# Layer with selective scan, routed experts and a shared expert

A Trainium2 kernel in raw Bass, and a series of changes to it. Each change is traced through the code, then its result is given.

Stage one walks `NCH` = 4 chunks of 512 tokens, prepares the normalised tokens, scan operands and expert lists, and stores intermediates such as `xn_d`, `xt_d` and `sz_d` in DRAM. Stages two and three run `STEPS` = 32 steps, each pairing one channel tile of the scan with one pair of experts: Pool gathers token rows by indirect DMA, PE forms the projections and state sums in PSUM, ACT, DVE and Pool share the elementwise work, and Pool scatter-adds weighted expert rows into `moe`. The shared expert, the output projection and the residuals follow, with operands split into high and low parts for the matmuls. Each engine has its own program inside a block, and explicit counting semaphores order the engines and the DMAs.

## The inputs

The reference program's inputs, by name, type and shape:

~~~text
L0_attn_hidden_states: float32 [1, 2048, 512]
L0_attn_in_proj_w: float32 [2048, 512]
L0_attn_conv_w: float32 [1024, 4]
L0_attn_conv_b: float32 [1024]
L0_attn_x_proj_w: float32 [64, 1024]
L0_attn_dt_proj_w: float32 [1024, 32]
L0_attn_dt_proj_b: float32 [1024]
L0_attn_A: float32 [1024, 16]
L0_attn_D: float32 [1024]
L0_attn_out_proj_w: float32 [512, 1024]
L0_ffn_gate_w: float32 [64, 512]
L0_ffn_w_gate: float32 [64, 512, 352]
L0_ffn_w_up: float32 [64, 512, 352]
L0_ffn_w_down: float32 [64, 352, 512]
L0_ffn_sw_gate: float32 [512, 704]
L0_ffn_sw_up: float32 [512, 704]
L0_ffn_sw_down: float32 [704, 512]
~~~

## The kernel

This version passes the check below. Parts that the changes do not touch are left out, as marked.

~~~python
from contextlib import ExitStack
import concourse.bass as bass
from concourse import mybir
F32 = mybir.dt.float32
I32 = mybir.dt.int32
U32 = mybir.dt.uint32
F32R = mybir.dt.float32r
ALU = mybir.AluOpType
ACT = mybir.ActivationFunctionType
AX = mybir.AxisListType.X
P = 128
T, H = 2048, 512
KH = H // P
CH = 512
NCH = T // CH
TJ = CH // P
DI, NS, RANK, TAPS = 1024, 16, 32, 4
ND = DI // P
STEPS = NCH * ND
E, TOPK, CAP, I = 64, 6, 64, 352
NP = E // 2
ISH = 704
NI = (ISH + P - 1) // P
ITAIL = ISH - (NI - 1) * P
IK = [(0, 128), (128, 128), (256, 96)]
XS = H + E
ROWS = T + CAP
GS = 2
NG = NS // GS
EPS = 1e-5
HD = P // 2
NB = 4
DB = P // NB
NM = NS // NB
JD = 4
BTC = JD * NS
GATHER_AT, SCATTER_AT = 0, 4
DT_AT, GATE_AT, HH_AT = 1, 3, 5
WEIGHT_AT, SOFTPLUS_AT, SILU_AT, DT_COPY_AT, DIAG_AT = 2, 3, 4, 5, 6
X_LO_AT, X_HI_AT = 4, 5
NBUF = 4
assert NP == STEPS
def stage1(nc, io, keep):
    with ExitStack() as ctx:
        def sb(name, shape, dt=F32):
            return ctx.enter_context(nc.sbuf_tensor(name, shape, dt))
        def ps(name, shape):
            return ctx.enter_context(nc.psum_tensor(name, shape, F32))
        def sem(name):
            return ctx.enter_context(nc.semaphore(name))
# ... lines 51 to 76 left out
        with ExitStack() as own:
            eioi = own.enter_context(nc.sbuf_tensor("expert_iota_i", [P, TJ, E], I32))
# ... lines 79 to 88 left out
        V = sb("rank_candidates", [E, CAP + CH])
# ... lines 90 to 121 left out
        s_dve, s_halo = sem("vector_chain"), sem("halo_moved")
        s_dt0ps, s_z0, s_dt0, s_spread = sem("first_dt_in_psum"), sem("first_softplus_parts"), sem("first_dt_ready"), sem("first_dt_spread")
        s_lid, s_lps2, s_idx = sem("lists_ready"), sem("lists_in_psum"), sem("lists_stored")
        s_xTs, s_btps, s_bt = sem("xnT_stored"), sem("BT_in_psum"), sem("BT_ready")
        order = [("x", 0), ("x", 1)]
        for d in range(2, ND):
            order += [("x", d)] + ([("gate", d - 2)] if d - 2 < ND // 2 else [])
        order += [("gate", d) for d in range(ND // 2, ND)]
        w_cut = (0, ND // 2, ND + ND // 2, 2 * ND)
        RSTD_AT, RANKS_TURN, X_TURN, SEARCHES, PER_CHUNK = 12, 12, 12, CAP // 16, (T // P) // (NCH - 1)
        bank = {tile: n % 2 for n, tile in enumerate(order)}
        XT_CUT = 5
        xt_v = io["xt_d"][0:STEPS].rearrange("(c d) p t -> c p d t", d=ND)
        xn_v = io["xn_d"][0:T, :].rearrange("(c j p) h -> c p j h", p=P, j=TJ)
        block = ctx.enter_context(nc.Block())
        @block.sync
        def _(sp):
            def load_x(c):
                if c > 0:
                    sp.wait_ge(s_x, 16 * c)
                sp.dma_start(x[:, TJ * c:TJ * c + TJ, :], io["x"][c * CH:(c + 1) * CH, :].rearrange("(j p) h -> p j h", p=P)).then_inc(s_x, 16)
# ... lines 143 to 151 left out
            sp.wait_ge(s_z, 1)
            sp.dma_start(io["xn_d"][T:ROWS, :], zero[0:CAP, :]).then_inc(s_zd, 16)
            def clear_sums(n):
                rows = slice(n * P, (n + 1) * P)
                for a in range(2):
                    sp.dma_start(io["moe"][a * ROWS:(a + 1) * ROWS, :][rows, :], zero[:, 0:H]).then_inc(s_zd, 16)
            def store_gates(c, tiles):
                for d in tiles:
                    sp.wait_ge(s_sz, ND * c + d + 1)
                    sp.dma_start(io["sz_d"][ND * c + d], sz[:, d % 2, :]).then_inc(s_szs[d % 2], 16)
            for c in range(NCH):
                sp.wait_ge(s_xnT, c + 1)
                sp.dma_start(io["xnT_d"][c], xnT[:, :, :]).then_inc(s_xTs, 16)
                store_gates(c, range(1))
                sp.wait_ge(s_sc, c + 1)
                sp.dma_start(xn_v[c], xs[:, :, :]).then_inc(s_xns, 16)
                store_gates(c, range(1, ND // 2))
                if c == NCH - 1:
# ... lines 170 to 175 left out
                    for b in range(NB):
                        for p in range(NB):
                            sp.dma_start(dtr0[DB * p:DB * p + DB, b, :], zl0[DB * b:DB * b + DB, :]).then_inc(s_spread, 16)
                for h in range(2):
                    for d in (ND // 2 + 2 * h, ND // 2 + 2 * h + 1):
                        store_gates(c, range(d, d + 1))
                        if c == NCH - 1:
                            sp.wait_ge(s_wlo, 2 * ND * c + X_TURN)
                            for a in range(2 * (d - ND // 2), 2 * (d - ND // 2) + 2):
                                keep["load_C"](sp, 0, a)
                    own = slice(0, XT_CUT) if h == 0 else slice(XT_CUT, ND)
                    sp.wait_ge(s_xt, ND * c + own.stop)
                    sp.dma_start(xt_v[c][:, own, :], xt[:, own, :]).then_inc(s_xts, 16)
                sp.wait_ge(s_ssm, c + 1)
                for h in range(2):
                    own = slice(c * CH + h * CH // 2, c * CH + (h + 1) * CH // 2)
                    sp.dma_start(io["ts_d"][c][:, h * CH // 2:(h + 1) * CH // 2], ssm[E * h:E * h + RANK, :]).then_inc(s_bcs, 16)
                    sp.dma_start(io["bc_d"][:, own], ssm[E * h + RANK:E * h + E, :]).then_inc(s_bcs, 16)
                if c == NCH - 1:
                    sp.wait_ge(s_val, NCH)
# ... lines 196 to 211 left out
            for b in range(2):
                sp.wait_ge(s_szs[b], 16 * STEPS // 2)
            sp.wait_ge(s_zd, 16 * (1 + 2 * T // P))
            sp.wait_ge(s_xns, 16 * NCH)
            sp.wait_ge(s_xts, 32 * NCH)
# ... lines 217 to 219 left out
        def _(pool):
            pool.memset(zero[:, :], 0.0).then_inc(s_z, 1)
            pool.memset(ident[:, :], 0.0).then_inc(s_ident, 1)
            pool.memset(mhalf[:, :], -0.5).then_inc(s_const, 1)
            pool.wait_ge(s_ident, 1)
            pool.affine_select(out=ident[:, :], in_=ident[:, :], compare_op=ALU.not_equal, fill=1.0, base=0,
                               pattern=[[-1, P]], channel_multiplier=1).then_inc(s_ident, 1)
            pool.iota(eioi[:, :, :], [[0, TJ], [1, E]], base=0, channel_multiplier=0).then_inc(s_const, 1)
            pool.iota(tioi[:, :], [[-P, NCH * TJ]], base=T, channel_multiplier=-1).then_inc(s_const, 1)
            pool.iota(sioi[:, :], [[1, CAP]], base=0, channel_multiplier=0).then_inc(s_const, 1)
            pool.memset(BT[:, NCH * BTC:], 0.0).then_inc(keep["s_sel"], 1)
            pool.wait_ge(s_const, 1)
            pool.wait_ge(s_ident, 2)
            def rstds(c):
                pool.wait_ge(s_var, c + 1)
                pool.tensor_tensor(rstd[:, :], vare[:, :], mhalf[:, :], ALU.pow).then_inc(s_rstd, 1)
            def w_lo(c, n):
                half, d = order[n]
                tile = d if half == "x" else ND + d
                pool.wait_ge(s_whi, 2 * ND * c + (n + 1))
                pool.tensor_tensor(wp[1][:, n % 2, :], win[:, tile, :], wp[0][:, n % 2, :], ALU.subtract).then_inc(s_wlo, 1)
            def x_lo(c):
                pool.wait_ge(s_xhi, c + 1)
                pool.tensor_tensor(xp[1][:, c % 2, :, :], xnT[:, :, :], xp[0][:, c % 2, :, :], ALU.subtract).then_inc(s_xlo, 1)
            def first_diagonals(k):
                pool.wait_ge(s_bt, 1)
                pool.wait_ge(s_xn, 2 * TJ)
                pool.tensor_tensor(diag[:, k, :].rearrange("p (a r) -> p a r", a=ND), sel[:, :].unsqueeze(1).to_broadcast([P, ND, HD]),
                                   BT[:, k * ND:k * ND + ND].unsqueeze(2).to_broadcast([P, ND, HD]), ALU.mult).then_inc(keep["s_diag"], 1)
            def first_dt():
                pool.wait_ge(s_z0, 4)
                pool.tensor_tensor(zl0, r0, zl0, ALU.add).then_inc(s_dt0, 1)
                pool.wait_ge(tile_in.s_xa, 32)
                pool.wait_ge(s_dt0, 1)
                by_row = "p (i j r) -> p i j r"
                pool.tensor_tensor(dtx[:, :].rearrange("p (j i r) -> p i j r", i=2, j=JD), zl0.rearrange(by_row, i=2, j=JD),
                                   tile_in.xa[:, 0, :].rearrange(by_row, i=2, j=JD), ALU.mult).then_inc(s_dt0, 1)
            rstds(0)
            pool.tensor_tensor(sel[:, :], ident[:, 0:P // 2], ident[:, P // 2:P], ALU.add).then_inc(keep["s_sel"], 1)
            pool.wait_ge(keep["s_sel"], 2)
            pool.tensor_tensor(sel4[:, :], sel[:, 0:DB], sel[:, DB:HD], ALU.add).then_inc(keep["s_sel"], 1)
            for c in range(NCH):
                for n in range(2 * ND):
                    w_lo(c, n)
                    if c < NCH - 1 and n == RSTD_AT:
                        rstds(c + 1)
                    if c == NCH - 1 and n == 1:
                        first_dt()
                    if c == NCH - 1 and 2 <= n < 2 + ND:
                        first_diagonals(n - 2)
                if c < NCH - 1:
                    x_lo(c + 1)
            pool.wait_ge(s_zd, 16 * (1 + 2 * T // P))
            for a in range(2):
                pool.dma_start(io["moe"][a * ROWS + T:(a + 1) * ROWS, :], io["moe"][a * ROWS:a * ROWS + CAP, :]).then_inc(keep["s_sc"], 16)
                pool.wait_ge(keep["s_sc"], 16 * a + 16)
        @block.vector
        def _(dve):
            dve.memset(xr[:, :, CH:CH + TAPS - 1], 0.0).then_inc(s_conv, ND)
            dve.memset(V[:, :], 0.0).then_inc(s_dve, 1)
            dve.wait_ge(s_const, 4)
            dve.tensor_copy(eio[:, :, :], eioi[:, :, :]).then_inc(s_dve, 1)
            dve.tensor_copy(tio[:, :], tioi[:, :]).then_inc(s_dve, 1)
            dve.tensor_copy(sio[:, :], sioi[:, :]).then_inc(s_dve, 1)
            done = [4]
            def chain(ins):
                done[0] += 1
                return ins.then_inc(s_dve, 1)
            def settled():
                dve.wait_ge(s_dve, done[0])
# ... lines 290 to 305 left out
            def conv(c, d):
                for k in range(TAPS - 1):
# ... lines 308 to 311 left out
                    ins = dve.scalar_tensor_tensor(xt[:, d, :], xr[:, d, k:k + CH], cw[:, d, k:k + 1],
                                                   xt[:, d, :], ALU.mult, ALU.add)
                    ins.then_inc(s_conv, 1) if k == TAPS - 2 else chain(ins)
            def softmax_shift(c):
                dve.wait_ge(s_lg, 2 * c + 2)
# ... lines 317 to 319 left out
            def scores(c):
# ... lines 321 to 324 left out
                settled()
                dve.tensor_tensor(xs[:, :, H:XS], ex[:, :, :], rs[:, :].unsqueeze(2).to_broadcast([P, TJ, E]), ALU.mult).then_inc(s_sc, 1)
                dve.wait_ge(s_sc, c + 1)
                for j in range(TJ):
                    chain(dve.max(m8[:, j, :], xs[:, j, H:XS]))
# ... lines 330 to 432 left out
            def silu(c, d):
                act.wait_ge(s_conv, ND * c + (ND + d + 1))
                act.activation(xt[:, d, :], xt[:, d, :], ACT.Silu).then_inc(s_xt, 1)
# ... lines 436 to 446 left out
            def take_BT(c):
                act.wait_ge(s_btps, c + 1)
                act.activation(BT[:, c * BTC:c * BTC + BTC].rearrange("p (j n) -> p j n", j=JD),
                               pT[:, 0, 0:JD * E].rearrange("p (j e) -> p j e", j=JD)[:, :, RANK:RANK + NS], ACT.Copy).then_inc(s_bt, 1)
# ... lines 451 to 513 left out
        def _(pe):
# ... lines 515 to 571 left out
            for c in range(NCH):
# ... lines 573 to 591 left out
                if c == NCH - 2:
                    pe.wait_ge(tile_in.s_wdt, 32)
                    pe.wait_ge(s_xhi, NCH)
                    pe.matmul(pT[:, 1, :], tile_in.wdt[:, :], tile_in.ts[:, :], start=True, stop=True).then_inc(s_dt0ps, 1)
            turn_BC(NCH - 1)
            pe.wait_ge(s_sz, ND * NCH)
            pe.wait_ge(s_lid, 4)
            pe.transpose(pL_gather, lid2[:, :], ident[0:NP, 0:NP])
            pe.transpose(pL_scatter, lid2s[:, :], ident[0:NP, 0:NP]).then_inc(s_lps2, 1)
def stages2and3(nc, io, keep):
    with ExitStack() as ctx:
        def sb(name, shape, dt=F32):
            return ctx.enter_context(nc.sbuf_tensor(name, shape, dt))
        def ps(name, shape):
            return ctx.enter_context(nc.psum_tensor(name, shape, F32))
        def sem(name):
            return ctx.enter_context(nc.semaphore(name))
# ... lines 609 to 621 left out
        with ExitStack() as own:
            dtr1 = own.enter_context(nc.sbuf_tensor("dt_blocks_odd", [P, NB, CH], F32))
            dA = own.enter_context(nc.sbuf_tensor("dA", [P, NBUF, GS, CH], F32))
# ... lines 625 to 632 left out
        hh = sb("expert_h", [P, I])
        wsc = sb("score_of_slot", [P, STEPS + 2])
        gi = sb("gather_rows", [P, 2], I32)
        pB = ps("p_dBx", [P, 2, GS * CH])
        pY = ps("p_y", [P, CH])
        pG, pU = ps("p_g", [P, CH]), ps("p_u", [P, CH])
        pM = ps("p_dt", [P, CH])
        s_wd = sem("w_down_loaded")
        s_xg = sem("tokens_gathered")
        s_gi, s_si = sem("gather_rows_set"), sem("scatter_rows_set")
        s_dtps, s_za, s_zr, s_ze, s_zl, s_dt, s_dtc = (
            sem("dt_in_psum"), sem("dt_abs_ready"), sem("dt_relu_ready"), sem("dt_exp_ready"), sem("dt_ln_ready"),
            sem("dt_ready"), sem("dt_copied"))
        s_dtr = [sem(f"dt_block{b}_loaded") for b in range(NB)]
        s_dtx, s_dxTps, s_dxT = sem("dtx_ready"), sem("dtxT_in_psum"), [sem(f"dtxT_ready{h}") for h in range(2)]
        s_bps, s_dA, s_scan, s_hc, s_sum, s_cry = (sem("dBx_in_psum"), sem("dA_ready"), sem("scan_done"), sem("hc_ready"),
                                                   sem("hc_summed"), sem("carry_saved"))
        s_se, s_hg = sem("sigmoid_parts"), sem("silu_g_ready")
        s_xTps, s_xT, s_gps, s_ups, s_sg, s_hh, s_hTps, s_hT, s_yps, s_yo = (
# ... lines 652 to 656 left out
        CLEARED = 7
# ... lines 658 to 661 left out
        gc = hb[:, :, :, :].rearrange("p q s t -> p (q s) t")
        wo = hc[0].rearrange("p b s t -> p (b s) t")
        swd = wd[:, :, :, :].rearrange("p a m h -> p (a m) h")
        ma, mb = rows2[:, 0:TJ, :], rows2[:, TJ:2 * TJ, :]
        res = gb
        pGs, pUs = ([pB[:, b, n * CH:(n + 1) * CH] for b in range(2)] for n in range(2))
        pO = [pY, pG, pU, pM]
        rows = [min(P, ISH - m * P) for m in range(NI)]
        NK = ND + NI
        tiles = [(gc[:, d, :], wo[:, d, :], P) for d in range(ND)] + [(hs[0:n, m, :], swd[0:n, m, :], n) for m, n in enumerate(rows)]
        def w_parts(part, m, a):
            return wparts[m % 2][:, 2 * part + a, :, 0:rows[m]]
        def k_parts(part, k, a):
            return kparts[0:tiles[k][2], 4 * part + 2 * (k % 2) + a, :]
        s_w3, s_xT3 = keep["s_w3"], keep["s_xT3"]
        s_wo, s_swd, s_gc, s_xc = sem("w_out_loaded"), sem("shared_down_loaded"), sem("gated_loaded"), sem("residuals_loaded")
        s_gu, s_sgs, s_hs, s_o = sem("shared_gu_in_psum"), sem("shared_silu_ready"), sem("shared_h_ready"), sem("out_in_psum")
        s_xhi, s_xlo = sem("x_hi_ready"), sem("x_lo_ready")
        s_whi, s_wlo = sem("shared_w_hi_ready"), sem("shared_w_lo_ready")
        s_khi, s_klo, s_kused = sem("out_hi_ready"), sem("out_lo_ready"), sem("out_parts_used")
        s_p1, s_base, s_res, s_st = sem("residual_part"), sem("residual_ready"), sem("out_ready"), [sem(f"out_stored{b}") for b in range(2)]
        tok = "(c j p) h -> c p j h"
        x_v = io["x"].rearrange(tok, p=P, j=TJ)
# ... lines 685 to 689 left out
        def _(sp):
            sp.sem_inc(s_gst, 32)
            sp.sem_inc(s_sz, 16)
            def load_wd(i):
                for m, (at, k) in enumerate(IK):
                    sp.dma_start(wd[0:k, :, m, :], io["w_down"][i][:, at:at + k, :].rearrange("a p h -> p a h")).then_inc(s_wd, 16)
            def spread_dt(n):
                sp.wait_ge(s_dtc, n + 1)
                for b in range(NB):
                    for p in range(NB):
                        sp.dma_start(dtr[n % 2][DB * p:DB * p + DB, b, :], dts[DB * b:DB * b + DB, :]).then_inc(s_dtr[b], 16)
            for b in range(NB):
                sp.sem_inc(s_dtr[b], 16 * NB)
            load_wd(0)
            for i in range(STEPS):
# ... lines 705 to 708 left out
                else:
                    sp.sem_inc(s_wdt, 32)
                sp.wait_ge(s_gps, i + 2)
                if i + 1 < STEPS:
                    tile_in.load_gate(sp, i + 1)
                else:
                    sp.dma_start(wg[:, :, :, :].rearrange("p a k i -> p (a k i)"), io["sw_gate"]).then_inc(s_w3[0], 16)
                sp.wait_ge(s_hc, NG * ND * c + 5)
                if c + 1 < NCH:
# ... lines 718 to 720 left out
                if i + 1 < STEPS:
                    sp.wait_ge(s_dA, NG * i + 1)
                    spread_dt(i + 1)
                sp.wait_ge(s_g, i + 1)
                sp.dma_start(sz[:, :], io["sz_d"][i]).then_inc(s_sz, 16)
                sp.dma_start(io["g_d"][i], gb[:, 1 - i % 2, :]).then_inc(s_gst, 16)
                sp.wait_ge(s_ups, i + 2)
                if i + 1 < STEPS:
                    tile_in.load_up(sp, i + 1)
                else:
                    sp.dma_start(wu[:, :, :, :].rearrange("p a k i -> p (a k i)"), io["sw_up"]).then_inc(s_w3[1], 16)
                sp.wait_ge(s_sum, 2 * i + 3)
                if i + 2 < STEPS:
# ... lines 734 to 738 left out
                if i + 1 == STEPS:
                    sp.dma_start(wo, io["w_out"]).then_inc(s_wo, 16)
            sp.wait_ge(s_hc, NG * STEPS + 4)
            sp.wait_ge(s_gst, 16 * (STEPS + 2))
            sp.dma_start(gc, g_v[0]).then_inc(s_gc, 16)
            sp.wait_ge(s_g, STEPS + 1)
            sp.dma_start(io["g_d"][STEPS], gb[:, 1, :]).then_inc(s_gst, 16)
            sp.wait_ge(s_yps, STEPS + 2)
            for m, n in enumerate(rows):
                sp.dma_start(swd[0:n, m, :], io["sw_down"][m * P:m * P + n, :]).then_inc(s_swd, 16)
            for c in range(1, NCH):
                load_xT(sp, c)
            sp.wait_ge(s_gst, 16 * (STEPS + 3))
            for b in range(NB):
                sp.wait_ge(s_dtr[b], 16 * NB * STEPS)
            sp.wait_ge(s_sc, 16 * (STEPS + 4))
            for b in range(2):
                sp.sem_inc(s_st[b], 16)
            def residual_inputs(c):
# ... lines 758 to 763 left out
            def store_out(c):
                for j in range(TJ):
                    sp.wait_ge(s_res, TJ * c + (j + 2))
                    sp.dma_start(out_v[c][j], res[:, j % 2, :]).then_inc(s_st[j % 2], 16)
            residual_inputs(0)
            store_out(0)
            for c in range(1, NCH):
                sp.wait_ge(s_kused, NK * c + 2)
                sp.dma_start(gc, g_v[c]).then_inc(s_gc, 16)
                residual_inputs(c)
                store_out(c)
# ... lines 775 to 777 left out
        def _(pool):
            def gather_rows(n, u):
                pool.tensor_copy(gi[:, u:u + 1], gidx[:, n:n + 1] if isinstance(n, int) else gidx[:, bass.ds(n, 1)]).then_inc(s_gi, 1)
            def gather(n, u):
                pool.wait_ge(s_gi, n + 1)
                pool.sem_inc(s_past, 1)
                pool.indirect_dma_start(xg[:, :], None, io["xn_d"],
                                        bass.IndirectOffsetOnAxis(ap=gi[:, u:u + 1].bitcast(U32), axis=0)).then_inc(s_xg, 16)
            def scatter_rows(n, u):
                pool.wait_ge(s_sc, 16 * n + 16)
                pool.tensor_copy(si[:, u:u + 1], sidx[:, n - 1:n] if isinstance(n, int) else sidx[:, bass.ds(n - 1, 1)]).then_inc(s_si, 1)
            def scatter(n, u):
                pool.wait_ge(s_yo, n + 1)
                pool.wait_ge(s_sc, 16 * n + 32)
                pool.wait_ge(s_si, n + 1)
                pool.sem_inc(s_past, 1)
                pool.indirect_dma_start(io["moe"], bass.IndirectOffsetOnAxis(ap=si[:, u:u + 1].bitcast(U32), axis=0),
                                        yo[:, u, :], None, compute_op=ALU.add).then_inc(s_sc, 16)
            gather_rows(0, 0)
            gather(0, 0)
            for t in (hh[:, :], wsc[:, :], sz):
                pool.memset(t, 0.0).then_inc(s_c0, 1)
            pool.iota(si[:, :], [[0, 2]], base=T, channel_multiplier=1).then_inc(s_si, 1)
            with pool.Fori(0, NCH // 2) as cc:
                for cp in range(2):
                    c = 2 * cc + cp
                    with pool.Fori(0, ND // 2) as j:
                        for u in range(2):
                            i = ND * c + (2 * j + u)
                            pool.wait_ge(s_C, 32 * ND * c + 32 * ND)
                            for g in range(NG):
                                m, b, q = g // NB, g % NB, g % NBUF
                                if g == GATHER_AT:
                                    gather_rows(i + 1, 1 - u)
                                if g == SCATTER_AT:
                                    scatter_rows(i + 1, 1 - u)
                                pool.wait_ge(s_sum, 2 * i + (m + 1))
                                pool.wait_ge(s_scan, NG * i + (g + 5))
                                pool.tensor_tensor(hc[m][:, b, :, :], hb[:, q, :, :],
                                                   Cb[:, NM * cp + GS * m:NM * cp + GS * m + GS, :], ALU.mult).then_inc(s_hc, 1)
                                if g == GATHER_AT:
                                    pool.wait_ge(s_xT, i + 1)
                                    gather(i + 1, 1 - u)
                                if g == SCATTER_AT:
                                    scatter(i, u)
            scatter(STEPS, 0)
            scatter_rows(STEPS + 1, 1)
            scatter(STEPS + 1, 1)
            pool.sem_inc(s_base, 1)
            with pool.Fori(0, NCH) as c:
                pool.wait_ge(s_xc, 48 * c + 48)
                pool.wait_ge(s_gu, NI * c + 1)
                for j in range(TJ):
                    pool.tensor_tensor(ma[:, j, :], ma[:, j, :], mb[:, j, :], ALU.add).then_inc(s_p1, 1)
                for j in range(TJ):
                    pool.wait_ge(s_p1, TJ * c + (j + 1))
                    own = xc[:, bass.ds(TJ * c + j, 1), :].rearrange("p a h -> p (a h)")
                    ins = pool.tensor_tensor(own, own, ma[:, j, :], ALU.add)
                ins.then_inc(s_base, 1)
        @block.vector
        def _(dve):
# ... lines 839 to 842 left out
            def next_dt(n):
                dve.wait_ge(s_zl, n + 1)
                dve.tensor_tensor(pM[:, :], pM[:, :], zl, ALU.add).then_inc(s_dt, 1)
# ... lines 846 to 851 left out
            def gate(n, u):
                dve.wait_ge(s_gst, 16 * n + 16)
                dve.wait_ge(s_sz, 16 * n + 16)
                dve.wait_ge(s_sum, 2 * n + 2)
                dve.tensor_tensor(gb[:, u, :], pY[:, :], sz, ALU.mult).then_inc(s_g, 1)
            for s_first in (s_dt, s_dtx):
                dve.sem_inc(s_first, 1)
# ... lines 859 to 896 left out
            def w_lo(tile, m):
                for a, w in enumerate(shared):
                    dve.wait_ge(s_whi, 2 * tile + (a + 1))
                    dve.tensor_tensor(w_parts(1, m, a), w[:, :, m * P:m * P + rows[m]], w_parts(0, m, a), ALU.subtract).then_inc(s_wlo, 1)
            def k_lo(c, k):
                for a, src in enumerate(tiles[k][:2]):
                    dve.wait_ge(s_khi, 2 * NK * c + (2 * k + a + 1))
                    dve.tensor_tensor(k_parts(1, k, a), src, k_parts(0, k, a), ALU.subtract).then_inc(s_klo, 1)
            def x_lo(c, k):
                dve.wait_ge(s_xhi, KH * c + KH)
                dve.tensor_tensor(xp[1][:, k, :], xT[:, bass.ds(KH * c + k, 1), :].rearrange("p a t -> p (a t)"), xp[0][:, k, :],
                                  ALU.subtract).then_inc(s_xlo, 1)
# ... lines 909 to 935 left out
        def _(act):
# ... lines 937 to 946 left out
            def softplus_log(n):
                act.wait_ge(s_zr, n + 1)
                act.wait_ge(s_ze, n + 1)
                act.activation(zl, zl, ACT.Ln, bias=1.0).then_inc(s_zl, 1)
# ... lines 951 to 956 left out
            def x_times_D(u, d):
                act.activation(xD, xa[:, u, :], ACT.Copy, scale=d).then_inc(s_xD, 1)
            def take_dtxT(n, part, used):
                act.wait_ge(s_dxTps, n + 1)
                if used is not None:
                    act.wait_ge(s_bps, used)
                own = slice(part * HD, part * HD + HD)
                act.activation(dtxT.rearrange("p (j d) -> p j d", j=JD)[:, :, own],
                               pM[:, :].rearrange("p (j d) -> p j d", j=JD)[:, :, own], ACT.Copy).then_inc(s_dxT[part], 1)
            def weight_outputs(n, u):
                col = wsc[:, n:n + 1] if isinstance(n, int) else wsc[:, bass.ds(n, 1)]
                act.wait_ge(s_yps, n + 1)
                act.wait_ge(s_sc, 16 * n + 16)
                act.activation(yo[:, u, :], pG[:, :], ACT.Copy, scale=col).then_inc(s_yo, 1)
            def take_hT(n):
                act.wait_ge(s_hTps, n + 1)
                act.activation(rows2[:, 7, 0:len(IK) * P], pU[:, 0:len(IK) * P], ACT.Copy).then_inc(s_hT, 1)
            for s_first in (s_za, s_zr, s_ze, s_zl, s_dtc):
                act.sem_inc(s_first, 1)
            take_dtxT(0, 0, None)
            act.wait_ge(s_c0, CLEARED)
            def steps(c, cp, j):
                    for u in range(2):
                        i = ND * c + (2 * j + u)
                        d = 2 * j + u
                        for g in range(NG):
                            q, b = g % NBUF, g % NB
                            row, at = (i + (ND - 1), g + NG - NBUF) if g < NBUF else (i + ND, g - NBUF)
                            act.wait_ge(s_scan, NG * i + (g + 1))
                            act.activation(carry[:, bass.ds(row, 1), GS * at:GS * at + GS].rearrange("p a b -> p (a b)"),
                                           hb[:, q, :, CH - 1], ACT.Copy).then_inc(s_cry, 1)
                            if g < NB:
                                act.wait_ge(s_dtr[g], 16 * NB * i + 16 * NB)
                            for s in range(GS):
                                ins = act.activation(dA[:, q, s, :], dtr[u][:, b, :], ACT.Exp,
                                                     scale=A[:, bass.ds(d, 1), GS * g + s:GS * g + s + 1].rearrange("p a b -> p (a b)"))
                            ins.then_inc(s_dA, 1)
                            if g == 0:
                                act.wait_ge(s_sum, 2 * i + 1)
                                act.wait_ge(s_xa, 16 * i + 16)
                                x_times_D(u, Dp[:, bass.ds(d, 1)])
                            if g == 1:
                                take_dtxT(i, 1, NG * i + 1)
                            if g == WEIGHT_AT:
                                weight_outputs(i, u)
                                act.wait_ge(s_xTps, i + 1)
                                for a in range(2):
                                    r = slice(CAP * a, CAP * a + CAP)
                                    act.activation(wsc[r, bass.ds(i + 2, 1)], xg[r, bass.ds(i + (H + NP * a), 1)], ACT.Copy)
                                act.activation(rows2[:, 6, :], pU[:, :], ACT.Copy).then_inc(s_xT, 1)
                            if g == SOFTPLUS_AT:
                                softplus_parts(i + 1, d + 1)
                                softplus_log(i + 1)
                            if g == DT_COPY_AT:
                                take_dt(i + 1, 16 * NB * i + 16 * NB)
                            if g == SILU_AT:
                                act.wait_ge(s_gps, i + 2)
                                act.activation(sg[:, :], pG[:, 0:I], ACT.Exp, scale=-1.0).then_inc(s_se, 1)
                            if g == SILU_AT + 1:
                                take_hT(i)
                                act.wait_ge(s_se, 2 * i + 1)
                                act.activation(sg[:, :], sg[:, :], ACT.Ln, bias=1.0).then_inc(s_se, 1)
                                act.wait_ge(s_se, 2 * i + 2)
                                act.activation(sg[:, :], sg[:, :], ACT.Exp, scale=-1.0).then_inc(s_sg, 1)
                            if g == DIAG_AT and c == NCH - 1 and u == 1:
                                act.wait_ge(s_xT3, 16)
                                act.wait_ge(s_bps, NG * ND * c + 1)
                                act.activation(xp[0][:, bass.ds(j, 1), :], xT[:, bass.ds(j, 1), :], ACT.Copy).then_inc(s_xhi, 1)
                            if g == DIAG_AT and c < NCH - 1:
                                for a in range(ND):
                                    ins = act.activation(
                                        diag[:, bass.ds(d + ND * (1 - cp), 1), a * HD:a * HD + HD].rearrange("p x r -> p (x r)"), sel[:, :],
                                        ACT.Copy, scale=BT[:, bass.ds(BTC * c + (BTC + ND * d + a), 1)])
                                ins.then_inc(s_diag, 1)
                            if g == NG - 1:
                                take_dtxT(i + 1, 0, NG * i + 7)
# ... lines 1033 to 1035 left out
            def w_hi(m, a):
                act.activation(w_parts(0, m, a), shared[a][:, :, m * P:m * P + rows[m]], ACT.Copy).then_inc(s_whi, 1)
            def silu(c, m):
                act.wait_ge(s_gu, NI * c + (m + 1))
                act.wait_ge(s_hs, NI * c + (m + 1))
                act.activation(sgs[0:rows[m], m % 2, :], pGs[m % 2][0:rows[m], :], ACT.Silu).then_inc(s_sgs, 1)
# ... lines 1042 to 1053 left out
            def x_hi(c):
                act.wait_ge(s_xT3, 16 * NCH)
                act.activation(xp[0], xT[:, bass.ds(KH * c, KH), :], ACT.Copy).then_inc(s_xhi, KH)
# ... lines 1057 to 1085 left out
        def _(pe):
# ... lines 1087 to 1090 left out
            pe.wait_ge(keep["s_sel"], 3)
            def dt_proj(n):
                pe.wait_ge(s_wdt, 32 * n + 32)
                pe.matmul(pM[:, :], wdt[:, :], ts[:, :], start=True, stop=True).then_inc(s_dtps, 1)
            def tokens_T(n):
                pe.wait_ge(s_xg, 16 * n + 16)
                xgk = xg[:, 0:H].rearrange("s (p k) -> s k p", k=KH)
                for k in range(KH):
                    ins = pe.transpose(pU[:, k * P:(k + 1) * P], xgk[:, k, :], ident[:, :])
                ins.then_inc(s_xTps, 1)
            def dtx_T(n):
                pe.wait_ge(s_dtx, n + 1)
                pe.wait_ge(s_dtc, n + 1)
                for j in range(JD):
                    ins = pe.transpose(pM[:, j * P:(j + 1) * P], dtx[:, j * P:(j + 1) * P], ident[:, :])
                ins.then_inc(s_dxTps, 1)
            def gate_or_up(pX, w, ks, s_done):
                for k in ks:
                    for a in range(2):
                        r = slice(CAP * a, CAP * a + CAP)
                        ins = pe.matmul(pX[r, 0:I], xgT[:, k, r], w[:, a, k, :], start=k == 0, stop=k == KH - 1)
                if KH - 1 in ks:
                    ins.then_inc(s_done, 1)
            def transpose_h(n):
                pe.wait_ge(s_hh, n + 1)
                for m, (at, k) in enumerate(IK):
                    ins = pe.transpose(pU[0:k, m * P:(m + 1) * P], hh[:, at:at + k], ident[:, :])
                ins.then_inc(s_hTps, 1)
            def down(n):
                pe.wait_ge(s_hT, n + 1)
                pe.wait_ge(s_wd, 16 * len(IK) * (n + 1))
                for m, (at, k) in enumerate(IK):
                    for a in range(2):
                        r = slice(CAP * a, CAP * a + CAP)
                        ins = pe.matmul(pG[r, :], hT[0:k, m, r], wd[0:k, a, m, :], start=m == 0, stop=m == len(IK) - 1)
                ins.then_inc(s_yps, 1)
            def dBx(i, cp, g):
                pe.wait_ge(s_scan, NG * i + (g + 3))
                pe.sem_inc(s_past, 1)
                m, b = g // NB, g % NB
                out = pB[:, g % 2, :].rearrange("p (i j r s) -> p i j s r", i=2, j=JD, s=GS)
                for j in range(JD):
                    for half in range(2):
                        k = slice(HD * half, HD * half + HD)
                        for p in range(NB):
                            at = (p % 2 * NM + GS * m) * HD
                            ins = pe.matmul(out[DB * p:DB * p + DB, half, j, :, :], dtxT[k, j * P + DB * b:j * P + DB * b + DB],
                                            diag[k, ND * cp + 2 * j + p // 2, at:at + GS * HD].rearrange("k (s r) -> k s r", s=GS),
                                            start=True, stop=True)
                ins.then_inc(s_bps, 1)
            def skip(i):
                pe.wait_ge(s_g, i + 1)
                pe.wait_ge(s_xD, i + 1)
                for b in range(NB):
                    own = slice(DB * b, DB * b + DB)
                    pe.matmul(pY[own, :], ident[:, own], xD, start=True, stop=False, skip_group_check=True)
            def sum_states(i, m, steps_ago):
                pe.wait_ge(s_hc, NG * i + (NB * m + 8 - NG * steps_ago))
                for s in range(GS):
                    for b in range(NB):
                        ins = pe.matmul(pY[DB * b:DB * b + DB, :], sel4[:, :], hc[m][:, b, s, :],
                                        start=False, stop=m == 1 and s == GS - 1, skip_group_check=True)
                ins.then_inc(s_sum, 1)
            pe.sem_inc(s_dtps, 1)
            dtx_T(0)
            pe.wait_ge(s_c0, CLEARED)
            for c in range(NCH):
                cp = c % 2
                with pe.Fori(0, ND) as d:
                    i = ND * c + d
                    pe.wait_ge(s_diag, ND * c + ND)
                    pe.wait_ge(s_dxT[0], i + 1)
                    dBx(i, cp, 0)
                    pe.wait_ge(s_hh, i + 1)
                    tokens_T(i)
                    pe.wait_ge(s_dxT[1], i + 1)
                    dt_proj(i + 1)
                    dBx(i, cp, 1)
                    pe.wait_ge(s_xT, i + 1)
                    pe.wait_ge(s_yo, i + 1)
                    pe.wait_ge(s_wg, 16 * i + 16)
                    gate_or_up(pG, wg, range(KH), s_gps)
                    dBx(i, cp, 2)
                    sum_states(i, 1, 1)
                    transpose_h(i)
                    dBx(i, cp, 3)
                    pe.wait_ge(s_hT, i + 1)
                    pe.wait_ge(s_wu, 16 * i + 16)
                    gate_or_up(pU, wu, range(KH // 2), s_ups)
                    dBx(i, cp, 4)
                    gate_or_up(pU, wu, range(KH // 2, KH), s_ups)
                    dtx_T(i + 1)
                    dBx(i, cp, 5)
                    skip(i)
                    dBx(i, cp, 6)
                    sum_states(i, 0, 0)
                    dBx(i, cp, 7)
                    pe.wait_ge(s_hg, i + 1)
                    down(i)
            pe.sem_inc(s_kused, 2)
            def shared_tile(c, m):
                n = rows[m]
                pe.wait_ge(s_hs, NI * c + (m + 1))
                for a, pX in enumerate((pGs, pUs)):
                    pe.wait_ge(s_wlo, 2 * NI * c + (2 * m + a + 1))
                    pe.sem_inc(s_past, 1)
                    parts = [(w, x, k) for w, x in ((1, 0), (0, 1), (0, 0)) for k in range(KH)]
                    for at, (w, x, k) in enumerate(parts):
                        ins = pe.matmul(pX[m % 2][0:n, :], w_parts(w, m, a)[:, k, :], xp[x][:, k, :],
                                        start=at == 0, stop=at == len(parts) - 1)
                ins.then_inc(s_gu, 1)
# ... lines 1202 to 1219 left out
            shared_tile(0, 1)
            pe.wait_ge(s_yo, STEPS + 1)
            down(STEPS)
            for m in range(2, NI):
                shared_tile(0, m)
            pe.wait_ge(s_g, STEPS + 1)
            pe.wait_ge(s_yo, STEPS + 2)
            pe.wait_ge(s_dxT[0], STEPS + 1)
            out_tiles(0)
            with pe.Fori(1, NCH) as c:
# ... lines 1230 to 1234 left out
class TileInputs:
    def __init__(self, nc, io, ctx):
        sb = lambda name, shape: ctx.enter_context(nc.sbuf_tensor(name, shape, F32))
# ... lines 1238 to 1243 left out
        self.s_wg = ctx.enter_context(nc.semaphore("w_gate_loaded"))
        self.s_wu = ctx.enter_context(nc.semaphore("w_up_loaded"))
        self.s_xa = ctx.enter_context(nc.semaphore("xt_for_dtx_loaded"))
        self.s_wdt = ctx.enter_context(nc.semaphore("dt_operands_loaded"))
    def load_xa(self, sp, i):
        sp.dma_start(self.xa[:, i % 2, :], self.io["xt_d"][i]).then_inc(self.s_xa, 16)
    def load_gate(self, sp, i):
        sp.dma_start(self.wg[:, :, :, :], self.io["w_gate"].rearrange("n a (p k) i -> n p a k i", k=KH)[i]).then_inc(self.s_wg, 16)
    def load_up(self, sp, i):
        sp.dma_start(self.wu[:, :, :, :], self.io["w_up"].rearrange("n a (p k) i -> n p a k i", k=KH)[i]).then_inc(self.s_wu, 16)
    def load_dt(self, sp, i):
        sp.dma_start(self.wdt[:, :], self.io["w_dt"][i % ND]).then_inc(self.s_wdt, 16)
        sp.dma_start(self.ts[:, :], self.io["ts_d"][i // ND]).then_inc(self.s_wdt, 16)
def layer_kernel(nc, io):
    with ExitStack() as ctx:
        sb = lambda name, shape, dt=F32: ctx.enter_context(nc.sbuf_tensor(name, shape, dt))
        sem = lambda name: ctx.enter_context(nc.semaphore(name))
        with ExitStack() as own:
            dtr0 = own.enter_context(nc.sbuf_tensor("dt_blocks_even", [P, NB, CH], F32))
            diag = own.enter_context(nc.sbuf_tensor("B_diagonals", [P, 2 * ND, CH], F32))
# ... lines 1264 to 1298 left out
        def load_xT(sp, c):
            sp.dma_start(keep["C"][:, KH * c:KH * c + KH, :], io["xnT_d"][c]).then_inc(keep["s_xT3"], 16)
        keep.update(load_C=load_C, load_xT=load_xT)
        with ExitStack() as first:
            keep["ssm"] = first.enter_context(nc.sbuf_tensor("x_proj_out", [2 * E, CH // 2], F32))
# ... lines 1304 to 1310 left out
def kernel(**inputs):
# ... lines 1312 to 1341 left out
    io = {k: nc.dram_tensor(f"in_{k}", a.shape, F32, kind="ExternalInput").ap() for k, a in arrays.items()}
    for name, shape in (("xn_d", (ROWS, XS)), ("moe", (2 * ROWS, H)), ("xt_d", (STEPS, P, CH)), ("sz_d", (STEPS, P, CH)),
                        ("g_d", (STEPS + 1, P, CH)), ("bc_d", (2 * NS, T)), ("ts_d", (NCH, RANK, CH)),
                        ("xnT_d", (NCH, P, KH, CH))):
        io[name] = nc.dram_tensor(name, shape, F32, kind="Internal").ap()
    io["out"] = nc.dram_tensor("out", (T, H), F32, kind="ExternalOutput").ap()
# ... lines 1348 to 1351 left out
~~~

## The check

Each version is built for the chip and then run in the instruction-level simulator with its race detector on. The run must end, and the outputs must be finite and agree with the reference within bounds. A version can fail by a data race (a PSUM bank conflict among them), a semaphore race, a deadlock, NaN or inf, wrong values, a read of memory that it has not written, or a refusal by the build. The simulator fills memory that was never written with NaN and refuses most reads of bytes that still belong to an earlier tile.

## Change 1, to the kernel above

~~~diff
--- before.py
+++ after.py
@@ -639,6 +639,7 @@
         pM = ps("p_dt", [P, CH])
         s_wd = sem("w_down_loaded")
         s_xg = sem("tokens_gathered")
+        s_yz = sem("zero_rows_set")
         s_gi, s_si = sem("gather_rows_set"), sem("scatter_rows_set")
         s_dtps, s_za, s_zr, s_ze, s_zl, s_dt, s_dtc = (
             sem("dt_in_psum"), sem("dt_abs_ready"), sem("dt_relu_ready"), sem("dt_exp_ready"), sem("dt_ln_ready"),
@@ -797,7 +798,11 @@
             gather(0, 0)
             for t in (hh[:, :], wsc[:, :], sz):
                 pool.memset(t, 0.0).then_inc(s_c0, 1)
+            pool.memset(yo[:, :, :], 0.0).then_inc(s_yz, 1)
             pool.iota(si[:, :], [[0, 2]], base=T, channel_multiplier=1).then_inc(s_si, 1)
+            pool.wait_ge(s_yz, 1)
+            for a in range(2):
+                pool.dma_start(io["moe"][a * ROWS + T:(a + 1) * ROWS, :], yo[0:CAP, 0, :]).then_inc(s_sc, 16)
             with pool.Fori(0, NCH // 2) as cc:
                 for cp in range(2):
                     c = 2 * cc + cp
@@ -975,6 +980,7 @@
                 act.sem_inc(s_first, 1)
             take_dtxT(0, 0, None)
             act.wait_ge(s_c0, CLEARED)
+            act.wait_ge(s_sc, 32)
             def steps(c, cp, j):
                     for u in range(2):
                         i = ND * c + (2 * j + u)
@@ -1154,39 +1160,40 @@
             pe.sem_inc(s_dtps, 1)
             dtx_T(0)
             pe.wait_ge(s_c0, CLEARED)
-            for c in range(NCH):
-                cp = c % 2
-                with pe.Fori(0, ND) as d:
-                    i = ND * c + d
-                    pe.wait_ge(s_diag, ND * c + ND)
-                    pe.wait_ge(s_dxT[0], i + 1)
-                    dBx(i, cp, 0)
-                    pe.wait_ge(s_hh, i + 1)
-                    tokens_T(i)
-                    pe.wait_ge(s_dxT[1], i + 1)
-                    dt_proj(i + 1)
-                    dBx(i, cp, 1)
-                    pe.wait_ge(s_xT, i + 1)
-                    pe.wait_ge(s_yo, i + 1)
-                    pe.wait_ge(s_wg, 16 * i + 16)
-                    gate_or_up(pG, wg, range(KH), s_gps)
-                    dBx(i, cp, 2)
-                    sum_states(i, 1, 1)
-                    transpose_h(i)
-                    dBx(i, cp, 3)
-                    pe.wait_ge(s_hT, i + 1)
-                    pe.wait_ge(s_wu, 16 * i + 16)
-                    gate_or_up(pU, wu, range(KH // 2), s_ups)
-                    dBx(i, cp, 4)
-                    gate_or_up(pU, wu, range(KH // 2, KH), s_ups)
-                    dtx_T(i + 1)
-                    dBx(i, cp, 5)
-                    skip(i)
-                    dBx(i, cp, 6)
-                    sum_states(i, 0, 0)
-                    dBx(i, cp, 7)
-                    pe.wait_ge(s_hg, i + 1)
-                    down(i)
+            with pe.Fori(0, NCH // 2) as cc:
+                for cp in range(2):
+                    c = 2 * cc + cp
+                    with pe.Fori(0, ND) as d:
+                        i = ND * c + d
+                        pe.wait_ge(s_diag, ND * c + ND)
+                        pe.wait_ge(s_dxT[0], i + 1)
+                        dBx(i, cp, 0)
+                        pe.wait_ge(s_hh, i + 1)
+                        tokens_T(i)
+                        pe.wait_ge(s_dxT[1], i + 1)
+                        dt_proj(i + 1)
+                        dBx(i, cp, 1)
+                        pe.wait_ge(s_xT, i + 1)
+                        pe.wait_ge(s_yo, i + 1)
+                        pe.wait_ge(s_wg, 16 * i + 16)
+                        gate_or_up(pG, wg, range(KH), s_gps)
+                        dBx(i, cp, 2)
+                        sum_states(i, 1, 1)
+                        transpose_h(i)
+                        dBx(i, cp, 3)
+                        pe.wait_ge(s_hT, i + 1)
+                        pe.wait_ge(s_wu, 16 * i + 16)
+                        gate_or_up(pU, wu, range(KH // 2), s_ups)
+                        dBx(i, cp, 4)
+                        gate_or_up(pU, wu, range(KH // 2, KH), s_ups)
+                        dtx_T(i + 1)
+                        dBx(i, cp, 5)
+                        skip(i)
+                        dBx(i, cp, 6)
+                        sum_states(i, 0, 0)
+                        dBx(i, cp, 7)
+                        pe.wait_ge(s_hg, i + 1)
+                        down(i)
             pe.sem_inc(s_kused, 2)
             def shared_tile(c, m):
                 n = rows[m]
~~~

Stages two and three gain a `memset` of `yo`, two DMAs from it into rows of `moe` and an ACT wait on `s_sc`, and the PE step loop becomes a `Fori` over `cc`. Two things are to be checked: whether each wait on `s_sc` implies completion of the transfers it guards, given all its increments, and whether `weight_outputs` writes `yo` only after those DMAs have read it.

Stage one's Pool program still ends with two transfers that carry `.then_inc(keep["s_sc"], 16)`, each waited for, which leaves the count at 32. The later stages count on the same semaphore: SP waits for `16 * (STEPS + 4)`, while Pool issues STEPS + 2 scatters. The new DMAs raise the count from 32 to 64. `act.wait_ge(s_sc, 32)` is thus met before either of them starts, and implies nothing about them.

Both new DMAs read `yo[0:CAP, 0, :]`, and their only completion signal is `s_sc`. At step 0 `weight_outputs(0, 0)` waits for `16 * n + 16` = 16, then writes all 128 partitions of `yo[:, 0, :]`, among them the 64 being read. No printed ACT wait ahead of that write asks for 64, so the write races with the DMA reads.

Later waits, such as `16 * n + 32` in `scatter`, fall short by the same 32. `scatter(0, u)` itself waits on `s_yo`, so the write to `yo` is met first.

Verdict: it fails with a data race.

Result: the version failed with a data race.

~~~text
RaceCondition: Single-core race (core 0)
WRITE(expert_y) without proper synchronization with prior op READ(expert_y) that updates scattered to 64, but this WRITE only waited on scattered >= 32. The prior op is SDMA packets on SWDGE queue 0 (qPoolDynamic) engines 0,1,2,3,4,5,6,7,8,9,10,11,12,13,14,15 (#4 on engine 0).
Prior Instruction I-3948 :  PL DMACopy out=[dt.float32@moe_set+2129920:[[512, 64], [1, 512]]] in=[dt.float32@expert_y_set:[[1024, 64], [1, 512]]] queue=qPoolDynamic mode=Copy oob_is_err=True cce_op=AluOpType.bypass single_packet=False ant_dge_precooked=False  update:S[scattered]+=16
[cut]
~~~

## Change 2, to the kernel above

~~~diff
--- before.py
+++ after.py
@@ -1154,39 +1154,40 @@
             pe.sem_inc(s_dtps, 1)
             dtx_T(0)
             pe.wait_ge(s_c0, CLEARED)
-            for c in range(NCH):
-                cp = c % 2
-                with pe.Fori(0, ND) as d:
-                    i = ND * c + d
-                    pe.wait_ge(s_diag, ND * c + ND)
-                    pe.wait_ge(s_dxT[0], i + 1)
-                    dBx(i, cp, 0)
-                    pe.wait_ge(s_hh, i + 1)
-                    tokens_T(i)
-                    pe.wait_ge(s_dxT[1], i + 1)
-                    dt_proj(i + 1)
-                    dBx(i, cp, 1)
-                    pe.wait_ge(s_xT, i + 1)
-                    pe.wait_ge(s_yo, i + 1)
-                    pe.wait_ge(s_wg, 16 * i + 16)
-                    gate_or_up(pG, wg, range(KH), s_gps)
-                    dBx(i, cp, 2)
-                    sum_states(i, 1, 1)
-                    transpose_h(i)
-                    dBx(i, cp, 3)
-                    pe.wait_ge(s_hT, i + 1)
-                    pe.wait_ge(s_wu, 16 * i + 16)
-                    gate_or_up(pU, wu, range(KH // 2), s_ups)
-                    dBx(i, cp, 4)
-                    gate_or_up(pU, wu, range(KH // 2, KH), s_ups)
-                    dtx_T(i + 1)
-                    dBx(i, cp, 5)
-                    skip(i)
-                    dBx(i, cp, 6)
-                    sum_states(i, 0, 0)
-                    dBx(i, cp, 7)
-                    pe.wait_ge(s_hg, i + 1)
-                    down(i)
+            with pe.Fori(0, NCH // 2) as cc:
+                for cp in range(2):
+                    c = 2 * cc + cp
+                    with pe.Fori(0, ND) as d:
+                        i = ND * c + d
+                        pe.wait_ge(s_diag, ND * c + ND)
+                        pe.wait_ge(s_dxT[0], i + 1)
+                        dBx(i, cp, 0)
+                        pe.wait_ge(s_hh, i + 1)
+                        tokens_T(i)
+                        pe.wait_ge(s_dxT[1], i + 1)
+                        dt_proj(i + 1)
+                        dBx(i, cp, 1)
+                        pe.wait_ge(s_xT, i + 1)
+                        pe.wait_ge(s_yo, i + 1)
+                        pe.wait_ge(s_wg, 16 * i + 16)
+                        gate_or_up(pG, wg, range(KH), s_gps)
+                        dBx(i, cp, 2)
+                        sum_states(i, 1, 1)
+                        transpose_h(i)
+                        dBx(i, cp, 3)
+                        pe.wait_ge(s_hT, i + 1)
+                        pe.wait_ge(s_wu, 16 * i + 16)
+                        gate_or_up(pU, wu, range(KH // 2), s_ups)
+                        dBx(i, cp, 4)
+                        gate_or_up(pU, wu, range(KH // 2, KH), s_ups)
+                        dtx_T(i + 1)
+                        dBx(i, cp, 5)
+                        skip(i)
+                        dBx(i, cp, 6)
+                        sum_states(i, 0, 0)
+                        dBx(i, cp, 7)
+                        pe.wait_ge(s_hg, i + 1)
+                        down(i)
             pe.sem_inc(s_kused, 2)
             def shared_tile(c, m):
                 n = rows[m]
~~~

The PE step loop over `c` changes from a Python `range` to a `Fori` over `cc` with an inner Python loop over `cp`. Two things are to be checked: whether every semaphore target formed from `c = 2 * cc + cp` and `i` takes the same value at each step as before, and whether every operand slice in the body, such as `diag` in `dBx`, needs only build-time indices.

`NCH // 2` is 2, so `cc` takes 0 and 1, and with `cp` in 0, 1 the value `c = 2 * cc + cp` runs 0, 1, 2, 3. In the loop it replaces, `cp` was `c % 2`, which gives 0, 1, 0, 1, the same sequence. Inside the body `c` appears only in `i = ND * c + d` and in `ND * c + ND`. The `s_diag` targets are therefore 8, 16, 24, 32 and `i` runs 0 to 31 in order. Every other target, such as `NG * i + (g + 3)` or `32 * n + 32`, is built from `i` and keeps its value at each step.

`d` was already a `Fori` variable, so `i` was never a build-time number and reaches only waits. The operands use Python values: `diag[k, ND * cp + 2 * j + p // 2, at:at + GS * HD]` takes `cp`, `j` and `p`; `pB` takes `g % 2`; `hc[m]` takes `m`. Because `cp` stays a Python loop, each slice is fixed at build. Pool's program already forms `c` from `cc` in this way for its waits.

Verdict: it passes the check.

Result: the version passed the check.

## Change 3, to the kernel above

~~~diff
--- before.py
+++ after.py
@@ -668,11 +668,15 @@
         pO = [pY, pG, pU, pM]
         rows = [min(P, ISH - m * P) for m in range(NI)]
         NK = ND + NI
-        tiles = [(gc[:, d, :], wo[:, d, :], P) for d in range(ND)] + [(hs[0:n, m, :], swd[0:n, m, :], n) for m, n in enumerate(rows)]
+        def at_rows(m):
+            return slice(P - ITAIL, P) if m == NI - 1 else slice(0, P)
+        tiles = [(gc[:, d, :], wo[:, d, :]) for d in range(ND)] + [(hs[at_rows(m), m, :], swd[at_rows(m), m, :]) for m in range(NI)]
         def w_parts(part, m, a):
-            return wparts[m % 2][:, 2 * part + a, :, 0:rows[m]]
+            if m == NI - 1:
+                return wparts[m % 2][:, 2 * part, :, ITAIL * a:ITAIL * a + ITAIL]
+            return wparts[m % 2][:, 2 * part + a, :, :]
         def k_parts(part, k, a):
-            return kparts[0:tiles[k][2], 4 * part + 2 * (k % 2) + a, :]
+            return kparts[at_rows(k - ND), 4 * part + 2 * (k % 2) + a, :]
         s_w3, s_xT3 = keep["s_w3"], keep["s_xT3"]
         s_wo, s_swd, s_gc, s_xc = sem("w_out_loaded"), sem("shared_down_loaded"), sem("gated_loaded"), sem("residuals_loaded")
         s_gu, s_sgs, s_hs, s_o = sem("shared_gu_in_psum"), sem("shared_silu_ready"), sem("shared_h_ready"), sem("out_in_psum")
@@ -745,7 +749,7 @@
             sp.dma_start(io["g_d"][STEPS], gb[:, 1, :]).then_inc(s_gst, 16)
             sp.wait_ge(s_yps, STEPS + 2)
             for m, n in enumerate(rows):
-                sp.dma_start(swd[0:n, m, :], io["sw_down"][m * P:m * P + n, :]).then_inc(s_swd, 16)
+                sp.dma_start(swd[at_rows(m), m, :], io["sw_down"][m * P:m * P + n, :]).then_inc(s_swd, 16)
             for c in range(1, NCH):
                 load_xT(sp, c)
             sp.wait_ge(s_gst, 16 * (STEPS + 3))
~~~

The last shared-expert tile's rows of `hs`, `swd` and `kparts` move to the upper partitions, and its gate and up weights share one `wparts` slot. Two things are to be checked: whether the writers of the last `hs` tile fill exactly the partitions that `tiles` now reads, and whether `w_parts` keeps that tile's gate and up columns disjoint and overwrites the slot only after its last use.

`ISH` = 704 gives `NI` = 6 and `ITAIL` = 64, so `at_rows(5)` is partitions 64 to 127. The kernel above read that tile as `hs[0:n, m, :]` with n = 64, so its values lie in partitions 0 to 63. The diff moves `tiles`, `k_parts` and the `swd` load. The lines that produce the tile stay: `shared_tile` writes `pX[m % 2][0:n, :]` and `silu` writes `sgs[0:rows[m], m % 2, :]`, both in partitions 0 to 63. For k = ND + 5 = 13, `k_lo` now takes `hs[64:128, 5, :]` as `src`. Those rows lie outside the filled half, and their bytes belong to whatever held that memory before `hs`.

For m = 5 `w_parts` puts the gate at columns 0 to 63 and the up weights at 64 to 127 of slot `2 * part`, which are disjoint. Tile 3's gate matmuls, the slot's last use, precede its up matmuls, so a guard that frees the up slot frees this one too. Nothing printed breaks this place; the read of `hs` breaks.

Verdict: it reads memory that it has not written, or goes out of bounds.

Result: the version read memory that it had not written, or went out of bounds.

~~~text
RuntimeError: Attempt to read data for sbuf tensor shared_h_rows (id: 10) accessed memory that's potentially conflicting with
  - B_diagonals (line 1267, 
~~~
